# A change to a kernel

A Trainium2 kernel in raw Bass. Each change is traced through the code before it is run; then its result is given, and at the end why.

## The inputs

From the reference program:

~~~python
kernel_name = 'mk_decoder_postln_d2_seqx_r8_8a0f2f'
~~~

The reference program's inputs, by name, type and shape:

~~~text
x: float32 [16, 64, 256]
ctx_2048: float32 [16, 64, 256]
mask_BxS2_ik0: int32 [16, 64]
L0_attn_Wq: float32 [256, 256]
L0_attn_Wk: float32 [64, 256]
L0_attn_Wv: float32 [64, 256]
L0_attn_memory: float32 [64, 64]
L0_attn_memory_norm: float32 [64, 1]
L0_attn_memory_weight: float32 [1]
L0_xattn_Wq: float32 [64, 64]
L0_xattn_bq: float32 [64]
L0_xattn_Wk: float32 [64, 64]
L0_xattn_bk: float32 [64]
L0_xattn_Wv: float32 [64, 64]
L0_xattn_bv: float32 [64]
L0_xattn_Wo: float32 [64, 64]
L0_xattn_bo: float32 [64]
L0_ffn_rw1: float32 [256, 128]
L0_ffn_rw2: float32 [128, 8]
L0_ffn_w1: float32 [8, 256, 1024]
L0_ffn_b1: float32 [8, 1024]
L0_ffn_w2: float32 [8, 1024, 256]
L0_ffn_b2: float32 [8, 256]
L1_attn_Wq: float32 [256, 256]
L1_attn_Wk: float32 [256, 256]
L1_attn_Wv: float32 [256, 256]
L1_attn_Wo: float32 [256, 256]
L1_attn_Wb: float32 [256, 16]
L1_xattn_Wq: float32 [256, 256]
L1_xattn_bq: float32 [256]
L1_xattn_Wk: float32 [256, 256]
L1_xattn_bk: float32 [256]
L1_xattn_Wv: float32 [256, 256]
L1_xattn_bv: float32 [256]
L1_xattn_Wo: float32 [256, 256]
L1_xattn_bo: float32 [256]
L1_xattn_ln_gamma: float32 [256]
L1_xattn_ln_beta: float32 [256]
L1_xattn_residual_scale: float32 []
L1_ffn_gate_weight: float32 [64, 256]
L1_ffn_inv_mapping: int32 [8, 8]
L1_ffn_mask_up_W: float32 [8, 256, 8]
L1_ffn_gate_W: float32 [8, 176, 256]
L1_ffn_gate_qa: float32 [8, 8, 8, 256]
L1_ffn_gate_qb: float32 [8, 8, 176, 8]
L1_ffn_gate_scale: float32 [8, 176]
L1_ffn_up_W: float32 [8, 176, 256]
L1_ffn_up_qa: float32 [8, 8, 8, 256]
L1_ffn_up_qb: float32 [8, 8, 176, 8]
L1_ffn_up_scale: float32 [8, 176]
L1_ffn_down_W: float32 [8, 256, 176]
L1_ffn_down_qa: float32 [8, 8, 8, 176]
L1_ffn_down_qb: float32 [8, 8, 256, 8]
L1_ffn_down_scale: float32 [8, 256]
L1_ffn_sh_gate_W: float32 [352, 256]
L1_ffn_sh_up_W: float32 [352, 256]
L1_ffn_sh_down_W: float32 [256, 352]
~~~

## The kernel

This version passes the check below. Parts that the changes do not touch are left out, as marked.

~~~python
from contextlib import ExitStack
import numpy as np
import concourse.bass as bass
from concourse import mybir
F32 = mybir.dt.float32
F16 = mybir.dt.float16
BF16 = mybir.dt.bfloat16
I32 = mybir.dt.int32
ALU = mybir.AluOpType
ACT = mybir.ActivationFunctionType
AX = mybir.AxisListType
P = 128
B, S, D = 16, 64, 256
NT = B * S // P
KC = D // P
XT_AFTER = (0, 2, 3, 4, 5)
BANK = 512
# ... lines 18 to 21 left out
E0, I0 = 8, 1024
# ... lines 23 to 31 left out
PACKS = {
    "consts": [("ident", P, (P,)), ("ones", P, (P,)), ("headmask0", P, (H0 // 2,)), ("headmask1", P, (8,)),
               ("angles", P, (2, D)), ("rep", P, (2, P)), ("rep_turned", P, (2, P)),
               ("lo_q", P, (1,)), ("lo_k", P, (1,)), ("selmax", P, (HX, P)),
               ("cos1", P, (DH1,)), ("sin1", P, (DH1,)), ("causal", P, (S,)), ("less_parity", P, (2,)), ("parity", P, (2,)), ("in_chunk", P, (1,)),
               ("reset8", P, (NT * E0,)), ("reset64", P, (NT * E1,)), ("row", P, (1,)),
               ("before", P, (P,)), ("full_tiles", P, (NT,)), ("tile_no", P, (ROW_TILES,))],
# ... lines 39 to 57 left out
    out, at = {}, 0
    for name, rows, shape in parts:
# ... lines 60 to 67 left out
    def __init__(self, sem, base=0, before=None):
        self.sem, self.n, self.base, self.before = sem, base, base, before
    def by(self, instruction):
        instruction.then_inc(self.sem, 1)
        self.n += 1
        return self.n
class Arena:
    def __init__(self, tensor, size):
        self.t, self.size, self.at = tensor, size, 0
# ... lines 77 to 98 left out
def build(nc, a):
    ctx = ExitStack()
    with ctx:
        def signal(name):
            return Signal(ctx.enter_context(nc.semaphore(name)))
        renamed = []
        def again(name, old, total):
            renamed.append((name, Signal(old.sem, total, old)))
            return renamed[-1][1]
        ARENA = 48000
        arena = Arena(ctx.enter_context(nc.sbuf_tensor("arena", [P, ARENA], F32)), ARENA)
        psum = ctx.enter_context(nc.psum_tensor("psum", [P, 8 * BANK], F32))
        def bank(i, n=1):
            return psum[:, i * BANK:(i + n) * BANK]
# ... lines 113 to 130 left out
        arena.at = keep
# ... lines 132 to 150 left out
        arena.at = both_at
# ... lines 152 to 159 left out
        elu_exp, elu_ready = signal("elu_exp"), signal("elu_ready")
        gate_exp, gate_ready, mem_ps, mem_read = (
            signal(n) for n in ("gate_exp", "gate_ready", "mem_ps", "mem_read"))
        s0_ps, s0_ready, t0_ps, pt0_ready, o0_ps, ov0_sb, ot0_ps, o0_read, xa_ready = (
            signal(n) for n in ("s0_ps", "s0_ready", "t0_ps", "pt0_ready", "o0_ps", "ov0_sb", "ot0_ps",
                                "o0_read", "xa_ready"))
        arena.at = keep
# ... lines 167 to 177 left out
        EARLY = range(6)
# ... lines 179 to 182 left out
        assert w2_at + len(EARLY) * IC0 * D <= both_at, (w2_at, both_at)
# ... lines 184 to 194 left out
        arena.at = keep
# ... lines 196 to 199 left out
        both = arena.take(E0, NT + 2)
# ... lines 201 to 203 left out
        marks = arena.take(NT, 2 * E0)
        earlier = arena.take(E0, NT + 2)
        active = arena.take(2 * E0)
        gates = arena.take(NT, E0)
        weight_c = arena.take(NT, 2 * E0)
# ... lines 209 to 226 left out
        ceb, ce4 = arena.take(D), arena.take(D)
# ... lines 228 to 231 left out
        wct = r1
        low0_at = arena.at
        assert low0_at <= w2_at - columns(PACKS["w_route0"])
        arena.at = w2_at
# ... lines 236 to 238 left out
        arena.at = w1_at
# ... lines 240 to 242 left out
        at = columns(PACKS["consts"][:[n for n, _, _ in PACKS["consts"]].index("angles")])
# ... lines 244 to 247 left out
        w12_in = {e: Signal(loaded[n].sem, 16) for e, n in ((6, "consts"), (7, "consts_late"))}
        b2_in = again("b2_in", gate_exp, 1)
# ... lines 250 to 252 left out
            signal(n) for n in ("r1_ps", "r1_sb", "lg_ps", "p_exp", "p_sub"))
        marks_ready, cnt_ps, wc_ready, wct_ps, wct_sb = (
            signal(n) for n in ("marks_ready", "cnt_ps", "wc_ready", "wct_ps", "wct_sb"))
        b1_gelu, ce_ps, b1_spread, ceb_sb, const_read = (
            signal(n) for n in ("b1_gelu", "ce_ps", "b1_spread", "ceb_sb", "const_read"))
        spots_ready = again("spots_ready", q_ps, 6)
        spots_ps = again("spots_ps", pt0_ready, B)
# ... lines 260 to 265 stand in the diff
        xst_sb = again("xst_sb", xa_ready, NT)
        up_ps = again("up_ps", t0_ps, B)
        hid_ready = again("hid_ready", ot0_ps, NT)
        down_ps = again("down_ps", s0_ps, B)
        ys_ready = signal("ys_ready")
        ys_out = [signal("ys_out_even"), signal("ys_out_odd")]
        back_in = [signal(f"back_in_{i}") for i in range(4)]
        w_a1_at = ARENA - columns(PACKS["w_attn1"])
        arena.at = w_a1_at
        w_a1 = arena.take(columns(PACKS["w_attn1"]))
        a1 = views(w_a1, PACKS["w_attn1"])
        arena.at = keep
# ... lines 278 to 280 left out
        arena.at = first1_at
        nd1, ti1 = arena.take(2, CH, CHUNKS * CH), arena.take(2, CH, CHUNKS * CH)
        arena.at = first1_at
# ... lines 284 to 294 left out
        arena.at = na1_at
        tst1, rm1 = arena.take(B * KC, CHUNKS * CH), arena.take(4, BANK)
# ... lines 297 to 300 left out
        arena.at = end1_at
# ... lines 302 to 323 left out
        g1_ps = again("g1_ps", ontx_ps, B)
        na_act = again("na_act", ontx_sb, B)
        na_dve = again("na_dve", otx_ps, B)
        gather_act = again("gather_act", yx_ps, B)
        gather_dve = again("gather_dve", yx_read, B)
        nd1_ps = again("nd1_ps", r1_ps, 2)
        nd1_sb = again("nd1_sb", r1_sb, 2)
# ... lines 331 to 338 stand in the diff
        ti1_ready = [signal(f"ti1_ready_{g}") for g in range(2)]
        ti1_out = [signal(f"ti1_out_{g}") for g in range(2)]
        tst1_in = [signal(f"tst1_in_{g}") for g in range(2)]
        arena.at = mid0_at
        k_kept = arena.take(KC, B * S)
        w_kv1 = arena.take(columns(PACKS["w_kv1"]))
        kv1 = views(w_kv1, PACKS["w_kv1"])
        assert arena.at <= w1_at
        arena.at = w2_at - columns(PACKS["w_route0"]) - 2 - B * P
        assert low0_at <= arena.at
        v_kept = arena.take(B, P)
        arena.at = w_a1_at - KC * B * S
# ... lines 351 to 365 left out
        arena.at = keep
        q5 = arena.take(KC, B * S)
        assert arena.at <= ft1_at
        arena.at = ft1_at
# ... lines 370 to 373 left out
        arena.at = xv1_at
# ... lines 375 to 391 left out
        arena.at = w_f1_at
        k5, v5 = arena.take(KC, B * S), arena.take(B, P)
        assert arena.at <= end1_at
        arena.at = w_f1_at
# ... lines 396 to 398 left out
        arena.at = keep
# ... lines 400 to 410 left out
        xe6 = arena.take(2, KC, BANK)
# ... lines 412 to 414 left out
        aw6 = arena.take(2, BANK)
        g6, h6 = arena.take(4, BANK), arena.take(2, BANK)
        ha6 = arena.take(2, BANK)
        qb6 = arena.take(2, P + TAILS)
        hs6 = arena.take(len(SHARED), BANK)
# ... lines 420 to 481 left out
        norm_no = {name: n for n, name in enumerate(NORM_PARTS)}
# ... lines 483 to 488 left out
        def _(sp):
            def fetch_expert(e, done):
                sp.dma_start(w2v[:, e, :, :], a["w2"][e]).then_inc(done.sem, 16)
            sp.dma_start(xt[:, :, 0:BANK], a["x_t"][:, :, 0:BANK]).then_inc(loaded["x"].sem, 16)
            sp.dma_start(w_a0, a["w_attn0"]).then_inc(loaded["w_attn0"].sem, 16)
            late = columns(PACKS["consts"][:[n for n, _, _ in PACKS["consts"]].index("selmax")])
# ... lines 495 to 497 left out
            sp.dma_start(xt[:, :, BANK:], a["x_t"][:, :, BANK:]).then_inc(loaded["x_late"].sem, 16)
            sp.dma_start(con[:, late:], a["consts"][:, late:]).then_inc(loaded["consts_late"].sem, 16)
            sp.dma_start(x, a["x"].rearrange("(j p) d -> p j d", p=P)).then_inc(loaded["x_rows"].sem, 16)
            sp.wait_ge(x_norm.sem, NT)
            sp.dma_start(w_r0, a["w_route0"]).then_inc(loaded["w_route0"].sem, 16)
            for e in EARLY:
# ... lines 504 to 510 stand in the diff
            b1_rows = a["w_route0"][:, b1_at:b1_at + E0 * IC0].rearrange("p (e c) -> p e c", c=IC0)
            def fetch_w1(r):
                e = sp.value_load(tile_e_i[0:1, r:r + 1], min_val=0, max_val=E0 - 1)
                if r >= 2:
                    sp.wait_ge(up_ps.sem, up_ps.base + 2 * (r - 1))
                sp.dma_start(w1_tile[:, r % 2, :, :], a["w1"][bass.ds(e, 1), :, :, :].rearrange("a p k i -> p (a k) i"))\
                  .then_inc(w1_in[r % 2].sem, 16)
# ... lines 518 to 590 left out
        def _(pool):
            def do(instruction, s=pool_step):
                pool.wait_ge(s.sem, s.by(instruction))
# ... lines 594 to 620 left out
            do(pool.tensor_copy(selm, c["selmax"]), selm_ready)
# ... lines 622 to 659 left out
            pool.tensor_copy(ident1, c["ident"])
# ... lines 661 to 667 left out
            do(pool.tensor_copy(spread1[0:32, :].rearrange("p (h i) -> p h i", i=CH), wide(c["ident"][0:32, 0:CH], 1, 8)))
            do(pool.tensor_copy(in_order1.rearrange("p (c i) -> p c i", i=CH),
                                c["ident"].rearrange("p (c w) -> p c w", c=CHUNKS)[:, :, 0:CH]), ti1_blank)
# ... lines 671 to 673 left out
            do(pool.tensor_copy(na1[96:P, 3, :, :].rearrange("p u (h i) -> p (u h) i", i=CH),
                                wide(c["ident"][96:P, 96:96 + CH], 1, B * KC * 8)), unit_pool)
            for w in range(3, 2 * NT):
                keys_by_head(w)
            pool.wait_ge(rest_ps.sem, rest_ps.base + 2 * 3 * GROUPS)
# ... lines 679 to 691 left out
            for i in range(4):
# ... lines 693 to 696 left out
                for r in range(2):
                    rows = slice(64 * r, 64 * r + 64)
# ... lines 699 to 708 left out
            for n in range(STEPS):
# ... lines 710 to 712 left out
                cols = slice(half * BANK, (half + 1) * BANK)
                for i, (kind, rows) in enumerate((("g", slice(0, P)), ("silu", slice(64, 64 + TAIL)))):
# ... lines 715 to 718 left out
        def _(pe):
            ident = c["ident"]
            def keep_clock(count, spare, eye=ident):
                for _ in range(count):
                    pe.matmul(bank(spare), eye, wide(eye, 1, BANK // P), start=True, stop=True)
            def turn_x(use, tiles=range(NT)):
                for j in tiles:
# ... lines 726 to 729 left out
                    for k in range(KC):
                        last = pe.transpose(bank(t % 2)[:, k * P:(k + 1) * P], x[:, j, k * P:(k + 1) * P], ident)
                    xt_ps.by(last)
            pe.wait_ge(loaded["w_attn0"].sem, 16)
            def project0(u):
# ... lines 735 to 738 left out
                for k in range(KC):
                    w = a0["wk"][:, k, :] if pair is None else a0["wq"][:, k, pair * P:(pair + 1) * P]
                    last = pe.matmul(bank(2 + u % 2), w, xt[:, k, n * BANK:(n + 1) * BANK],
# ... lines 742 to 766 left out
            def replicate(u):
# ... lines 768 to 772 left out
                for g in range(2):
                    for i, w in enumerate((c["rep"], c["rep_turned"])):
                        for p in range(2):
                            rows = slice(64 * p, 64 * p + 64)
                            last = pe.matmul(replicated(u, p)[:, g * D:(g + 1) * D], w[rows, g, :], qr[rows, u % 2, i, :],
                                             start=(i == 0), stop=(i == 1), tile_position=(64 * p, 0), skip_group_check=True)
# ... lines 779 to 792 left out
            def scores0(b):
# ... lines 794 to 796 left out
                for pair in range(2):
                    for r in range(2):
                        for e in range(2):
                            rows = slice(64 * e + 32 * r, 64 * e + 32 * r + 32)
                            last = pe.matmul(bank(2 * (b % 2) + r)[64 * e:64 * e + 64, pair * D:(pair + 1) * D],
                                             q0[rows, pair, b * S:(b + 1) * S],
                                             kb0[rows, b, :, :].rearrange("p h t -> p (h t)"), start=True, stop=True,
                                             tile_position=(64 * e + 32 * r, 64 * e), skip_group_check=True)
                s0_ps.by(last)
            def memory0(j):
                if j >= 4 and j % 2 == 0:
                    pe.wait_ge(mem_read.sem, j - 2)
                for pair in range(2):
                    for e in range(2):
                        rows = slice(64 * e, 64 * e + 64)
                        at = (j % 2) * 130 + pair * 65
                        last = pe.matmul(bank(2 + 4 * (j // 2 % 2) + e)[:, at:at + 65], sig0[rows, pair, j * P:(j + 1) * P],
                                         a0["mem"][rows, :], start=True, stop=True, tile_position=(64 * e, 0),
                                         skip_group_check=True)
                mem_ps.by(last)
            def turn_scores0(b):
# ... lines 818 to 820 left out
                for r in range(2):
                    for pair in range(2):
                        for n in range(2):
                            at = (2 * r + pair) * D + n * P
                            to = (2 * r + n) * D + pair * P
                            last = pe.transpose(bank(4, 2)[:, to:to + P], sm0[:, b % 2, at:at + P], ident)
                t0_ps.by(last)
            def values0(b):
# ... lines 829 to 833 left out
                for q in range(4):
                    last = pe.matmul(bank(6)[32 * q:32 * q + 32, (b % 2) * D:(b % 2 + 1) * D], vb0[:, b, q, :],
                                     pt0[:, b % 2, q, :], start=True, stop=True, tile_position=(0, 32 * q),
                                     skip_group_check=True)
                o0_ps.by(last)
            def turn_out0(j):
# ... lines 840 to 842 left out
                for g in range(NQ):
                    last = pe.transpose(bank(7)[:, g * P:(g + 1) * P], ov0[:, j % 2, g, :], ident)
# ... lines 845 to 864 left out
            pe.wait_ge(elu_ready.sem, 1)
# ... lines 866 to 887 left out
            keep_clock(4, 3)
            def head_rows(h):
                return 32 * (h % 4), 32 * (h % 4) + 32, h // 4
            def first_scores_x(u, tc):
# ... lines 892 to 895 left out
                last = pe.matmul(bank(u % 2)[:, tc * D:(tc + 1) * D], stack["q"][r0:r1, b, g, tc * P:(tc + 1) * P],
                                 stack["k"][r0:r1, b, g, :], start=True, stop=True, tile_position=(r0, 0))
# ... lines 898 to 907 left out
            def keys_by_queries(b, h, n, sc):
                r0, r1, g = head_rows(h)
                pe.matmul(bank(2 + 2 * (n % 2) + h % 2)[:, sc * D:(sc + 1) * D],
                          stack["k"][r0:r1, b, g, sc * P:(sc + 1) * P], stack["q"][r0:r1, b, g, :],
                          start=(sc == 0), stop=False, tile_position=(r0, 0), skip_group_check=True)
            def less_max(b, h, n):
                r0, _, _ = head_rows(h)
                return pe.matmul(bank(2 + 2 * (n % 2) + h % 2), selm[r0:r0 + 32, h, :],
                                 wide(nmtx[r0:r0 + 32, b % 2, :], 1, 2), start=False, stop=True,
                                 tile_position=(r0, 0), skip_group_check=True)
# ... lines 918 to 934 left out
            def values_x(b, g, sc):
# ... lines 936 to 942 left out
                for q in range(4):
                    last = pe.matmul(bank(6)[32 * q:32 * q + 32, 0:D], vx[:, b, sc, q, 32 * g:32 * g + 32],
                                     ptx[:, (n + q // 2) % 4, q % 2, sc, :], start=(g == 0 and sc == 0),
                                     stop=(g == 1 and sc == 1), tile_position=(0, 32 * q))
                if sc == 1:
                    pvx_done.by(last)
            def turn_out_x(b):
# ... lines 950 to 952 left out
                for tc in range(2):
                    last = pe.transpose(bank(7)[:, tc * P:(tc + 1) * P], otx[:, b % 2, tc * P:(tc + 1) * P], ident)
                otx_ps.by(last)
            def turn_back_x(b):
                pe.wait_ge(onx_ready.sem, b + 1)
                for tc in range(2):
                    last = pe.transpose(bank(7)[0:S, D + tc * P:D + (tc + 1) * P], onx[:, b % 2, tc, :], ident)
# ... lines 960 to 963 left out
            for u in range(NT, 2 * NT + 1):
                if u < 2 * NT:
                    project(u)
                if u == NT + 1:
                    keep_clock(1, 3)
                if u > NT:
                    replicate(u - 1)
            keep_clock(3, 3)
            pe.wait_ge(st_ready.sem, 4 * NT)
            pe.wait_ge(selm_ready.sem, 2)
            for u in range(2 * LEAD):
                for tc in range(2):
                    first_scores_x(u, tc)
                keep_clock(1, 5, ident16)
                if u == HX:
                    turn_max(0)
            for b in range(B + 1):
                for p in range(PAIRS):
# ... lines 982 to 989 left out
                    if b == B and p >= 1:
                        keep_clock(2, 5, ident16)
# ... lines 992 to 1003 left out
            def unseen(e):
                for ic in range(IC0):
                    q = ic % 4
                    last = pe.matmul(bank(3)[32 * q:32 * q + E0, 0:D], b1_cols[:, e, ic, :], w2v[:, e, ic, :],
                                     start=(e == 0 and ic == q), stop=(e == E0 - 1 and ic >= 4),
                                     tile_position=(0, 32 * q))
                if e == E0 - 1:
# ... lines 1011 to 1031 stand in the diff
                for n in range(2):
                    if r >= 1:
                        pe.wait_ge(hid_ready.sem, hid_ready.base + 2 * (r - 1) + n + 1)
                    for i in range(4):
                        features = slice((4 * n + i) * P, (4 * n + i + 1) * P)
                        for k in range(KC):
                            last = pe.matmul(bank(n)[:, i * P:(i + 1) * P],
# ... lines 1039 to 1051 left out
            keep_clock(2, 5)
            turn_x(1)
            pe.wait_ge(loaded["w_route0"].sem, 16)
            for n in range(2):
                pe.wait_ge(xt_sb.sem, 4 * n + 4)
                for k in range(KC):
                    last = pe.matmul(bank(2 + n), r0["rw1"][:, k, :], xt[:, k, n * BANK:(n + 1) * BANK],
# ... lines 1059 to 1065 left out
            pe.wait_ge(b1_spread.sem, 1)
            pe.wait_ge(w12_early.sem, 16 * len(EARLY))
            for e in range(3):
                unseen(e)
            pe.wait_ge(marks_ready.sem, 1)
            pe.matmul(bank(6)[:, 0:E0 * (NT + 1)], c["before"], both[:, :, 1:NT + 2], start=True, stop=False)
            pe.wait_ge(marks_ready.sem, 2)
# ... lines 1073 to 1107 stand in the diff
                n, m = u // 2 % 2, u % 2
                if u >= 4:
                    pe.wait_ge(xt_sb.sem, 2 * NT + 4 * n + 4)
                if u >= 2:
                    pe.wait_ge(kq5_sb.sem, u - 1)
                w, src = (kv1["wk"], ct5) if u < 4 else (x1["wq"], xt)
                for k in range(KC):
                    last = pe.matmul(bank(kq_bank(u)), w[:, k, m * P:(m + 1) * P],
                                     src[:, k, n * BANK:(n + 1) * BANK], start=(k == 0), stop=(k == KC - 1))
# ... lines 1117 to 1138 left out
            for j in range(NT):
# ... lines 1140 to 1147 left out
                for i in range(2):
                    for k in range(KC):
                        for n in range(CHUNKS):
                            at = k * B * S + (2 * j + i) * S + n * CH
                            pe.matmul(bank(3 + 2 * (j % 2))[32 * n:32 * n + 32, i * D:(i + 1) * D],
                                      xt_on[:, at:at + 32], a1["wvb"][:, k, 0:D], start=(k == 0), stop=(k == KC - 1),
                                      tile_position=(0, 32 * n))
# ... lines 1155 to 1158 left out
            def turn_heads1(j):
# ... lines 1160 to 1162 left out
                for half, parts in enumerate(((qk1[:, j, 0:D], kw1[:, j % 2, :]), (qk1[:, j, D:2 * D],))):
                    if j >= 1:
                        pe.wait_ge(ft_sb.sem, 2 * (j - 1) + half + 1)
                    for n, src in enumerate(parts):
                        for k in range(KC):
                            last = pe.transpose(bank(6 + half)[:, (2 * n + k) * P:(2 * n + k + 1) * P],
                                                src[:, k * P:(k + 1) * P], ident)
                    tr1_ps.by(last)
            def keys_by_keys(m):
# ... lines 1172 to 1180 left out
                for u in range(4):
                    b, k = 2 * m + u // 2, u % 2
                    at = slice(b * S, (b + 1) * S)
                    for r in range(4):
                        rows = slice(32 * r, 32 * r + 32)
                        last = pe.matmul(
# ... lines 1187 to 1189 left out
                            start=True, stop=True, tile_position=(32 * r, 0), skip_group_check=True)
                        if u == 3:
                            g1_ps.by(last)
            def turn_diagonal(g):
# ... lines 1194 to 1199 left out
                for i in range(CH):
                    last = pe.transpose(bank(4 * g + i // 4)[:, (i % 4) * P:(i % 4 + 1) * P],
                                        rows[:, g * P:(g + 1) * P, i], ident)
                    if i % 4 == 3:
                        nd1_ps.by(last)
            keep_clock(8, 0)
# ... lines 1206 to 1210 left out
            keep_clock(3, 6)
# ... lines 1212 to 1227 left out
            def turn_probs1(w):
# ... lines 1229 to 1231 left out
                for i in range(4):
                    last = pe.transpose(bank(7)[:, i * P:(i + 1) * P], sm1[:, w % 2, i * P:(i + 1) * P],
                                        ident)
                pt_ps.by(last)
            def rest_of_chunk(t):
# ... lines 1237 to 1244 left out
                rows = slice(0, 32 * (chunk + 1))
                for m in range(2):
                    n = 2 * t + m
                    if n >= 4:
                        pe.wait_ge(rm1_ready.sem, rm1_ready.base + n - 3)
# ... lines 1250 to 1253 left out
                    rest_ps.by(last)
            def solved_chunk(t):
# ... lines 1256 to 1261 left out
                for m in range(2):
                    pe.wait_ge(rm1_ready.sem, rm1_ready.base + 2 * t + m + 1)
                    for q in range(4):
                        u = UNITS * group + 4 * m + q
                        last = pe.matmul(bank(4 + t % 2)[32 * q:32 * q + CH, m * P:(m + 1) * P],
                                         tst1[:, u, chunk * CH:(chunk + 1) * CH],
                                         rm1[:, (2 * t + m) % 4, q * P:(q + 1) * P], start=True, stop=True,
                                         tile_position=(0, 32 * q))
                solve_ps.by(last)
            for w in range(EARLY_W):
                scores1(w)
                if w == 0:
                    keep_clock(16, 5)
                if w >= 1:
                    keep_clock(2, 5, ident1)
# ... lines 1277 to 1312 left out
            def turn_out1(j):
# ... lines 1314 to 1316 left out
                for k in range(KC):
                    last = pe.transpose(bank(2 + j % 2)[:, k * P:(k + 1) * P], on1[:, j % 2, k * P:(k + 1) * P],
                                        ident)
# ... lines 1320 to 1328 left out
            def scores5(j):
# ... lines 1330 to 1332 left out
                for i in range(2):
                    b = 2 * j + i
                    for k in range(KC):
                        for r in range(2):
                            for quad in range(4):
                                g, e = divmod(quad, 2)
                                rows, at = slice(32 * quad, 32 * quad + 32), ((i * KC + k) * 2 + r) * S
                                last = pe.matmul(bank(2 + 2 * (j % 2) + g)[64 * e:64 * e + 64, at:at + S],
                                                 kb5[rows, b, k, r, :], q5[rows, k, b * S:(b + 1) * S], start=True, stop=True,
                                                 tile_position=(32 * quad, 64 * e), skip_group_check=True)
# ... lines 1343 to 1352 left out
            def turn_out5(j):
# ... lines 1354 to 1356 left out
                for k in range(KC):
                    last = pe.transpose(bank(0)[:, k * P:(k + 1) * P], on5[:, j % 2, k * P:(k + 1) * P], ident)
# ... lines 1359 to 1390 left out
            for j in range(NT + 2):
# ... lines 1392 to 1398 left out
                if j == NT + 1:
                    keep_clock(3, 5)
                if j >= 2:
                    out5(j - 2)
            def gate_up(lhs_gate, lhs_up, c4, n):
                for i, w in enumerate((lhs_gate, lhs_up)):
# ... lines 1405 to 1408 left out
                    for k in range(KC):
                        last = pe.matmul(bank(v % 4)[0:SHARED[c4], :], w[:, k, c4 * P:c4 * P + SHARED[c4]],
                                         xt[:, k, n * BANK:(n + 1) * BANK], start=(k == 0), stop=(k == KC - 1))
                    sh_ps.by(last)
            def fuse_in(n):
# ... lines 1414 to 1417 left out
                cols = slice(half * BANK, (half + 1) * BANK)
                for k in range(KC):
                    bank_free(pe, (("x", k), n))
                for k in range(KC):
                    rows = slice(32 * k, 32 * k + KX)
# ... lines 1423 to 1451 left out
            def outputs(n):
# ... lines 1453 to 1456 left out
                for i in range(2):
                    for u in range(2):
                        cols = slice(u * D, (u + 1) * D)
# ... lines 1460 to 1471 left out
            keep_clock(6, 5)
# ... lines 1473 to 1480 left out
            def shared_down(n, tiles):
                pe.wait_ge(sh_h.sem, sh_h.base + len(SHARED) * (n + 1))
                for t in tiles:
                    for c4, rows in enumerate(SHARED):
# ... lines 1485 to 1491 left out
            for j in range(NT):
                last = pe.transpose(bank(6 + j // 4)[0:E1, (j % 4) * P:(j % 4 + 1) * P], prob6[:, j, :], ident)
# ... lines 1494 to 1505 left out
            for j in range(NT):
                last = pe.transpose(bank(6 + j // 4)[0:FX * KX + FX, (j % 4) * P:(j % 4 + 1) * P], mt6[:, j, :], ident)
# ... lines 1508 to 1528 left out
        def _(act):
            def do(instruction, s=act_step):
                act.wait_ge(s.sem, s.by(instruction))
            def copy_xt(use, tiles=range(NT)):
                for j in tiles:
                    t = (use - 1) * NT + j
                    act.wait_ge(xt_ps.sem, t + 1)
                    xt_sb.by(act.activation(xt[:, :, j * P:(j + 1) * P],
                                            bank(t % 2)[:, 0:D].rearrange("p (k n) -> p k n", k=KC), ACT.Copy))
# ... lines 1538 to 1540 left out
            def normalise_x(tiles):
                for j in tiles:
                    x_norm.by(act.activation(x[:, j, :], x[:, j, :], ACT.Identity, scale=rstd[:, j:j + 1],
                                             bias=shift[:, j:j + 1]))
            def keep_project0(u):
                n, pair = PROJECT0[u]
                act.wait_ge(q_ps.sem, u + 1)
                at = slice(n * BANK, (n + 1) * BANK)
                q_sb.by(act.activation(kt0[:, at] if pair is None else q0[:, pair, at], bank(2 + u % 2), ACT.Copy))
            def hi_part(u):
                for p in range(2):
# ... lines 1552 to 1554 left out
                    hi_ready.by(act.activation(hi16[:, u % 2, p, :], replicated(u, p), ACT.Copy))
            def keep_v0(i):
# ... lines 1557 to 1561 left out
                for r in range(2):
                    rows = slice(64 * r, 64 * r + 64)
# ... lines 1564 to 1583 left out
            for n in range(NT):
# ... lines 1585 to 1588 left out
                vx_sb.by(act.activation(dst, src.rearrange("p a (x h c) -> p a x h c", h=2, c=DHX), ACT.Copy))
# ... lines 1590 to 1595 left out
            def keep_values0(b):
# ... lines 1597 to 1601 left out
                ov0_sb.by(act.activation(ov0[:, b // 2 % 2, :, (b % 2) * S:(b % 2 + 1) * S],
                                         bank(6)[:, (b % 2) * D:(b % 2 + 1) * D].rearrange("p (g s) -> p g s", g=NQ), ACT.Copy))
# ... lines 1604 to 1613 left out
            def copy_max(b):
# ... lines 1615 to 1617 left out
                nmtx_sb.by(act.activation(nmtx[:, b % 2, :], bank(6).bitcast(BF16)[:, 2 * D:3 * D], ACT.Copy))
            def copy_out(b):
# ... lines 1620 to 1622 left out
                otx_sb.by(act.activation(otx[:, b % 2, :], bank(6)[:, 0:D], ACT.Copy))
            def copy_back(b):
# ... lines 1625 to 1627 left out
                ontx_sb.by(act.activation(ontx[0:S, b % 2, :], bank(7)[0:S, D:2 * D], ACT.Copy))
# ... lines 1629 to 1647 left out
            ln_sqrt("1b", NT - 1, NT)
            copy_xt(1, range(2, NT))
            act.wait_ge(loaded["w_route0"].sem, 16)
            b1_gelu.by(act.activation(b1g, r0["b1"], ACT.Gelu))
            for n in range(2):
                act.wait_ge(r1_ps.sem, n + 1)
# ... lines 1654 to 1663 stand in the diff
                for n in range(2):
                    act.wait_ge(up_ps.sem, up_ps.base + 2 * r + n + 1)
                    for i in range(4):
                        ic = 4 * n + i
                        last = act.activation(hidt[:, r % 2, ic * P:(ic + 1) * P], bank(n)[:, i * P:(i + 1) * P], ACT.Gelu,
                                              bias=b1_tile[:, r % 4, ic:ic + 1])
                    hid_ready.by(last)
            def keep_project5(u):
# ... lines 1672 to 1674 left out
                kq5_sb.by(act.activation(dst[:, m, n * BANK:(n + 1) * BANK], bank(kq_bank(u)), ACT.Identity,
# ... lines 1676 to 1678 left out
            for i in range(4):
                act.wait_ge(v5_ps.sem, i + 1)
                v5_sb.by(act.activation(v_kept[:, 4 * i:4 * i + 4, :].rearrange("p b x -> p (b x)"), bank(4 + i % 2), ACT.Copy))
# ... lines 1682 to 1686 left out
            for j in range(NT):
# ... lines 1688 to 1690 left out
                act.activation(qk1[:, j, :], bank(2 + 2 * (j % 2)), ACT.Copy)
# ... lines 1692 to 1702 left out
            def keep_products(m):
                for r in range(2):
                    act.wait_ge(g1_ps.sem, g1_ps.base + 4 * m + r + 1)
                    na_act.by(act.activation(
                        na1[:, :, 4 * m:4 * m + 4, 32 * r:32 * r + 32],
                        bank((4 * m + r) % 6).rearrange("p (c u x) -> p c u x", c=CHUNKS, u=4), ACT.Copy))
            def gather(g):
                act.wait_ge(na_act.sem, na_act.base + 2 * 4 * (g + 1))
                act.wait_ge(na_dve.sem, na_dve.base + 2 * 4 * (g + 1))
                gather_act.by(act.activation(na1[64:96, 0, g * CH:(g + 1) * CH, :], na1[64:96, 2, g * CH:(g + 1) * CH, :],
                                             ACT.Copy))
            for j in range(NT + 1):
                if j < NT:
                    act.wait_ge(tr1_ps.sem, 2 * j + 1)
                    act.activation(qt1[:, :, j * P:(j + 1) * P], bank(6)[:, 0:D].rearrange("p (k t) -> p k t", k=KC),
                                   ACT.Copy)
                    if j == 0:
                        act.wait_ge(pads_blank.sem, pads_blank.base + 2)
                    for k in range(KC):
                        last = act.activation(
                            kbt1[k][:, 2 * j:2 * j + 2, :, 0:CH].rearrange("p b c i -> p (b c) i"),
                            bank(6)[:, D + k * P:D + (k + 1) * P].rearrange("p (a i) -> p a i", i=CH), ACT.Copy)
# ... lines 1725 to 1736 left out
            for n in range(2 * CHUNKS):
                g, ib = divmod(n, CHUNKS)
                act.wait_ge(nd1_ps.sem, nd1_ps.base + n + 1)
                nd1_sb.by(act.activation(
                    nd1[:, g, :, :].rearrange("p j (c i) -> p i c j", c=CHUNKS)[:, 4 * ib:4 * ib + 4, :, :],
                    bank(n).rearrange("p (i c j) -> p i c j", i=4, c=CHUNKS)[:, :, :, 0:CH], ACT.Copy))
            for chunk in (1, 2):
# ... lines 1744 to 1747 left out
                rows = slice(32 * chunk, 32 * chunk + 32)
                unit_act.by(act.activation(na1[rows, chunk, :, :].rearrange("p u (h i) -> p (u h) i", i=CH),
                                           wide(c["ident"][rows, 32 * chunk:32 * chunk + CH], 1, B * KC * 8), ACT.Copy))
# ... lines 1751 to 1753 left out
            def keep_probs(w):
# ... lines 1755 to 1758 left out
                pt_sb.by(act.activation(pt1[:, w, :], bank(7), ACT.Copy))
            def keep_solved(t):
                chunk = t // GROUPS
                act.wait_ge(solve_ps.sem, solve_ps.base + t + 1)
                for q in range(3):
                    xv_act.by(act.activation(group_units(t, q)[32 * chunk:32 * chunk + CH],
                                             bank(4 + t % 2)[32 * q:32 * q + CH, 0:D].rearrange("p (m x) -> p m x", m=2),
                                             ACT.Copy))
# ... lines 1767 to 1778 left out
            for j in range(NT):
# ... lines 1780 to 1782 left out
                ot1_sb.by(act.activation(ot1[:, j % 2, :, :], bank(2 + j % 2)[:, 0:D]
                                         .rearrange("p (k t) -> p k t", k=KC), ACT.Copy))
# ... lines 1785 to 1794 left out
            def copy_out5(j):
# ... lines 1796 to 1798 left out
                ot5_sb.by(act.activation(ot5[:, j % 2, :, :], bank(0)[:, 0:D]
                                         .rearrange("p (k t) -> p k t", k=KC), ACT.Copy))
# ... lines 1801 to 1826 left out
            parts6 = list(enumerate(SHARED))
            shared_silu(0, parts6)
            for i in range(2):
                act.wait_ge(wd6_ps.sem, wd6_ps.base + i + 1)
                wd6_sb.by(act.activation(wd6[0:E1, i * BANK:(i + 1) * BANK], bank(6 + i)[0:E1, :], ACT.Copy))
# ... lines 1832 to 1834 left out
            for i in range(2):
                act.wait_ge(wt6_ps.sem, wt6_ps.base + i + 1)
                wt6_sb.by(act.activation(wt6[0:FX * KX + FX, i * BANK:(i + 1) * BANK], bank(6 + i)[0:FX * KX + FX, :],
                                         ACT.Copy))
            shared_silu(1, parts6[1:])
            for n in range(STEPS):
                for i, (kind, src, dst) in enumerate((("g", slice(0, P), slice(0, P)),
                                                      ("t", slice(0, TAIL), slice(64, 64 + TAIL)))):
# ... lines 1843 to 1849 left out
            def normalise_act(tiles):
                act.wait_ge(less_mean6.sem, less_mean6.base + tiles[0] // 4 + 1)
                for j in tiles:
# ... lines 1853 to 1858 left out
        def _(dve):
            def do(instruction, s=dve_step):
                dve.wait_ge(s.sem, s.by(instruction))
# ... lines 1862 to 1880 left out
            def normalise_tiles(tiles):
                for j in tiles:
# ... lines 1883 to 1943 left out
            for u in range(NT + 1):
# ... lines 1945 to 1948 left out
                if u == 7:
                    dve.wait_ge(elu_exp.sem, 1)
                    do(dve.tensor_scalar(sig0, sig0, 1.0, -1.0, ALU.min, ALU.add))
                    do(dve.tensor_tensor(out=sig0, in0=q0, in1=sig0, op=ALU.max), elu_ready)
# ... lines 1953 to 1993 left out
            def add_x(b):
                j, half = b // 2, slice(64 * (b % 2), 64 * (b % 2) + 64)
# ... lines 1996 to 2002 left out
            do(dve.tensor_copy(ident16, c["ident"]), selm_ready)
# ... lines 2004 to 2035 left out
            first3, second3, both3 = marks[:, :, 0:E0], marks[:, :, E0:2 * E0], both[:, :, 1:NT + 1].rearrange("p e j -> p j e")
# ... lines 2037 to 2052 left out
            dve.wait_ge(cnt_ps.sem, 1)
# ... lines 2054 to 2057 left out
            do(dve.tensor_tensor_scan(end0[:, 1:E0 + 1], c["ones"][:, 0:E0], tiles0, 0.0, ALU.mult, ALU.add))
            do(dve.scalar_tensor_tensor(out=place, in0=wide(end0[:, 0:E0], 1, NT), scalar=float(P),
                                        in1=ranks0[:, 0:NT, :], op0=ALU.mult, op1=ALU.add))
            do(dve.tensor_tensor(out=placed.rearrange("p j (s e) -> p j s e", s=2),
                                 in0=marks.rearrange("p j (s e) -> p j s e", s=2), in1=wide(place, 2, 2),
# ... lines 2063 to 2073 left out
            for half in range(2):
                mine = slice(half * NT, (half + 1) * NT)
# ... lines 2076 to 2093 left out
            dve.wait_ge(cnt_ps.sem, 2)
# ... lines 2095 to 2100 left out
            do(dve.tensor_tensor(out=weight_c[:, :, E0:2 * E0], in0=slot_a, in1=level0, op=ALU.add))
            do(dve.tensor_tensor(out=weight_c[:, :, 0:E0], in0=weight_c[:, :, E0:2 * E0], in1=gates,
                                 op=ALU.subtract), wc_ready)
            dve.wait_ge(ce_ps.sem, 1)
            do(dve.tensor_copy(ce4, bank(3)[:, 0:D]), ce4_sb)
            def copy_rows(r):
                dve.wait_ge(xst_ps.sem, xst_ps.base + r + 1)
                if r >= 2:
                    dve.wait_ge(up_ps.sem, up_ps.base + 2 * (r - 1))
# ... lines 2110 to 2123 stand in the diff
                        dve.wait_ge(ys_out[r % 2].sem, ys_out[r % 2].base + 16 * (r // 2 - 1))
                    ys_ready.by(dve.tensor_copy(ys[:, r % 2, :], bank(4 + r % 2)[:, 0:D]))
            for n in range(4):
                dve.wait_ge(back_in[n].sem, 32)
                for slot in range(2):
                    for j in (2 * n, 2 * n + 1):
# ... lines 2130 to 2174 left out
            def gather(g):
                dve.wait_ge(na_act.sem, na_act.base + 2 * 4 * (g + 1))
                units = slice(g * CH, (g + 1) * CH)
                for chunk in (1, 3):
                    rows = slice(32 * chunk, 32 * chunk + 32)
# ... lines 2180 to 2205 left out
            def own_heads(t):
                for m in range(2):
                    n = 2 * t + m
                    dve.wait_ge(rest_ps.sem, rest_ps.base + n + 1)
                    if n >= 4:
                        dve.wait_ge(solve_ps.sem, solve_ps.base + n // 2 - 1)
                    do(dve.tensor_tensor(out=rm1[:, n % 4, :].rearrange("p (u h v) -> p u h v", u=4, h=8),
                                         in0=bank(n % 4).rearrange("p (u h v) -> p u h v", u=4, h=8),
                                         in1=wide(wide(c["headmask1"], 2, DH1), 1, 4), op=ALU.mult), rm1_ready)
# ... lines 2215 to 2388 left out
            def inputs6(n):
                f, half = n // 2, n % 2
                for k in range(KC):
# ... lines 2392 to 2394 left out
                    do(dve.tensor_tensor(out=xe6[:, half, k, :], in0=bank(ring[("x", k), n] % 4),
                                         in1=xt[:, k, half * BANK:(half + 1) * BANK], op=ALU.add), mid_dve)
# ... lines 2397 to 2404 left out
            def hidden6(n, i):
                kind, src, rows = (("u", slice(0, P), P), ("t", slice(64, 64 + TAIL), TAIL))[i]
# ... lines 2407 to 2412 left out
            def ranks6(n):
# ... lines 2414 to 2417 left out
                do(dve.tensor_tensor(out=aw6[:, half, :], in0=bank(ring[("a", 0), n] % 4),
                                     in1=we6[:, f % BUFS, half * BANK:(half + 1) * BANK], op=ALU.mult), mid_dve)
            def down_ranks6(n):
                half = n % 2
                dve.wait_ge(mid_ps.sem, mid_ps.base + ring[("d", 0), n] + 1)
                for u in range(2):
                    cols, rows = slice(u * D, (u + 1) * D), slice(64 * u, 64 * u + 64)
                    last = dve.tensor_tensor(out=ha6[64:P, half, cols], in0=bank(ring[("d", 0), n] % 4)[rows, 0:D],
                                             in1=we6[rows, n // 2 % BUFS, half * BANK + u * D:half * BANK + (u + 1) * D],
# ... lines 2427 to 2459 left out
def constants():
# ... lines 2461 to 2463 left out
    k["ident"] = np.eye(P, dtype=n)
    k["ones"] = np.ones((P, P), n)
# ... lines 2466 to 2481 left out
    k["selmax"] = np.broadcast_to((r[:, None, None] % 32 == i(HX)[None, :, None]), (P, HX, P)).astype(n)
# ... lines 2483 to 2499 left out
    for name, rows, shape in parts:
# ... lines 2501 to 2503 left out
def chunks(w, rows=P):
# ... lines 2505 to 2507 left out
def kernel(**inputs):
# ... lines 2509 to 2533 left out
    w["b1"], w["b2"] = g["L0_ffn_b1"], g["L0_ffn_b2"]
# ... lines 2535 to 2588 left out
    for name, rows in (("rows", B * S), ("returned", 2 * B * S + ROW_TILES * P)):
# ... lines 2590 to 2595 left out
~~~

## The check

Each version is built for the chip and then run in the instruction-level simulator with its race detector on. The run must end, and the outputs must be finite and agree with the reference within bounds. A version can fail by a data race, a semaphore race, a deadlock, NaN or inf, wrong values, a read of memory that it has not written, or a refusal by the build. The simulator fills memory that was never written with NaN and refuses most reads of bytes that still belong to an earlier tile.

## Change 1, to the kernel above

~~~diff
--- before.py
+++ after.py
@@ -260,6 +260,7 @@
         ce4_sb = again("ce4_sb", ov0_sb, B)
         ce_sum = again("ce_sum", o0_ps, B)
         tiles_ready = again("tiles_ready", q_sb, 6)
+        const_ps = again("const_ps", elu_ready, 1)
         rows_out = signal("rows_out")
         xs_in = [signal("xs_in_even"), signal("xs_in_odd")]
         xst_ps = again("xst_ps", mem_ps, NT)
@@ -331,8 +332,8 @@
         ti1_blank = again("ti1_blank", lg_ps, 1)
         unit_act = again("unit_act", p_exp, 1)
         unit_pool = again("unit_pool", p_sub, 1)
-        rest_ps = again("rest_ps", wct_ps, 2)
-        rm1_ready = again("rm1_ready", wct_sb, 2)
+        rest_ps = again("rest_ps", wct_ps, 1)
+        rm1_ready = again("rm1_ready", wct_sb, 4)
         solve_ps = again("solve_ps", cnt_ps, 2)
         xv_act = again("xv_act", ce_ps, 1)
         xv_dve = again("xv_dve", ceb_sb, 1)
@@ -504,7 +505,8 @@
                 fetch_expert(e, w12_early)
             sp.wait_ge(x_norm.sem, 2 * NT)
             sp.dma_start(a["rows"].rearrange("(j p) d -> p j d", p=P), x).then_inc(rows_out.sem, 16)
-            sp.dma_start(ceb[E0:2 * E0, :], a["b2"]).then_inc(b2_in.sem, 16)
+            for q in range(4):
+                sp.dma_start(ceb[32 * q + E0:32 * q + 2 * E0, :], a["b2"]).then_inc(b2_in.sem, 16)
             for e in range(len(EARLY), E0):
                 fetch_expert(e, w12_in[e])
             b1_at = columns(PACKS["w_route0"][:2])
@@ -1011,21 +1013,26 @@
                     ce_ps.by(last)
             def sum_unseen():
                 pe.wait_ge(ce4_sb.sem, ce4_sb.base + 1)
-                ce_sum.by(pe.matmul(bank(2)[0:E0, 0:D], c["selmax"][:, 0:E0, 0], ce4, start=True, stop=True))
+                for q in range(4):
+                    last = pe.matmul(bank(2)[32 * q:32 * q + E0, 0:D], c["selmax"][:, 0:E0, 0], ce4, start=True, stop=True,
+                                     tile_position=(0, 32 * q))
+                ce_sum.by(last)
             def turn_rows(r):
                 pe.wait_ge(xs_in[r % 2].sem, xs_in[r % 2].base + 16 * (r // 2 + 1))
                 if r >= 2:
                     pe.wait_ge(xst_sb.sem, xst_sb.base + r - 1)
-                if r == 2:
-                    pe.wait_ge(ceb_sb.sem, 1)
-                if 4 <= r < NT + 4:
-                    pe.wait_ge(const_read.sem, r - 3)
                 for k in range(KC):
                     last = pe.transpose(bank(6 + r % 2)[:, k * P:(k + 1) * P], xs[:, r % 2, k * P:(k + 1) * P], ident)
-                if 2 <= r <= NT + 1:
-                    last = pe.matmul(bank(6 + r % 2)[:, D:2 * D], wct[0:2 * E0, (r - 2) * P:(r - 1) * P], ceb[0:2 * E0, :],
-                                     start=True, stop=True)
                 xst_ps.by(last)
+            def const_rows(half):
+                pe.wait_ge(ceb_sb.sem, 1)
+                if half:
+                    pe.wait_ge(const_read.sem, 2)
+                for q in range(4):
+                    rows, b, at = slice(32 * q, 32 * q + 2 * E0), (2, 3, 6, 7)[q], (0, 0, D, D)[q]
+                    last = pe.matmul(bank(b)[:, at:at + D], wct[rows, half * P:(half + 1) * P], ceb[rows, :], start=True,
+                                     stop=True, tile_position=(32 * q, 0))
+                const_ps.by(last)
             def up(r):
                 pe.wait_ge(w1_in[r % 2].sem, w1_in[r % 2].base + 32 * (r // 2 + 1))
                 pe.wait_ge(xst_sb.sem, xst_sb.base + r + 1)
@@ -1073,35 +1080,40 @@
             cnt_ps.by(pe.matmul(bank(6)[:, 0:E0 * (NT + 1)], c["ones"], earlier[:, :, 0:NT + 1], start=False, stop=True))
             for e in EARLY[3:]:
                 unseen(e)
+            for j in range(NT):
+                last = pe.matmul(bank(5)[:, 0:2 * E0], c["ones"], marks[:, j, :], start=(j == 0), stop=(j == NT - 1))
+            cnt_ps.by(last)
+            pe.wait_ge(w12_in[6].sem, w12_in[6].base + 16)
+            unseen(6)
             for half in range(2):
                 pe.wait_ge(lanes_ready.sem, half + 1)
                 for n in range(half * NT, (half + 1) * NT):
                     last = pe.matmul(bank(4)[:, 0:ROW_TILES], in_lane[:, n, :], in_tile[:, n, :], start=(n == 0),
                                      stop=(n == 2 * NT - 1))
             spots_ps.by(last)
-            for j in range(NT):
-                last = pe.matmul(bank(5)[:, 0:2 * E0], c["ones"], marks[:, j, :], start=(j == 0), stop=(j == NT - 1))
-            cnt_ps.by(last)
-            for e in range(len(EARLY), E0):
-                pe.wait_ge(w12_in[e].sem, w12_in[e].base + 16)
-                unseen(e)
+            pe.wait_ge(w12_in[7].sem, w12_in[7].base + 16)
+            unseen(7)
+            keep_clock(2, 7)
             pe.wait_ge(wc_ready.sem, 1)
             for i in range(2):
-                for t in range(4):
-                    last = pe.transpose(bank(i)[0:2 * E0, t * P:(t + 1) * P], weight_c[:, 4 * i + t, :], ident)
-                wct_ps.by(last)
+                for q in range(4):
+                    last = pe.matmul(bank(0)[32 * q:32 * q + 2 * E0, i * P:(i + 1) * P], weight_c[:, 4 * i + q, :], ident,
+                                     start=True, stop=True, tile_position=(0, 32 * q))
+            wct_ps.by(last)
             pe.wait_ge(tiles_ready.sem, tiles_ready.base + 1)
-            pe.wait_ge(b2_in.sem, b2_in.base + 16)
+            pe.wait_ge(b2_in.sem, b2_in.base + 64)
             turn_rows(0)
             for r in range(ROW_TILES + 1):
                 if r + 1 < ROW_TILES:
                     turn_rows(r + 1)
                 if r == 0:
-                    pe.wait_ge(wct_sb.sem, 2)
+                    pe.wait_ge(wct_sb.sem, 4)
                 if r < ROW_TILES:
                     up(r)
                 if r == 0:
                     sum_unseen()
+                if r in (2, 4):
+                    const_rows(r // 2 - 1)
                 if r >= 1:
                     down(r - 1)
             def project5(u):
@@ -1654,10 +1666,10 @@
                 r1_sb.by(act.activation(r1[:, n * BANK:(n + 1) * BANK], bank(2 + n), ACT.Gelu))
             act.wait_ge(p_sub.sem, 1)
             p_exp.by(act.activation(prob, prob, ACT.Exp))
-            for i in range(2):
-                act.wait_ge(wct_ps.sem, i + 1)
-                wct_sb.by(act.activation(wct[0:2 * E0, i * BANK:(i + 1) * BANK], bank(i)[0:2 * E0, :],
-                                         ACT.Copy))
+            act.wait_ge(wct_ps.sem, 1)
+            for q in range(4):
+                rows = slice(32 * q, 32 * q + 2 * E0)
+                wct_sb.by(act.activation(wct[rows, 0:2 * P], bank(0)[rows, 0:2 * P], ACT.Copy))
             for r in range(ROW_TILES):
                 if r >= 2:
                     act.wait_ge(down_ps.sem, down_ps.base + r - 1)
@@ -2110,14 +2122,22 @@
                 xst_sb.by(dve.tensor_copy(xst[:, r % 2, :, :].rearrange("p k t -> p (k t)"), bank(6 + r % 2)[:, 0:D]))
                 if r == 1:
                     dve.wait_ge(ce_sum.sem, ce_sum.base + 1)
-                    do(dve.tensor_copy(ceb[0:E0, :], bank(2)[0:E0, 0:D]), ceb_sb)
-                if 2 <= r <= NT + 1:
-                    const_read.by(dve.tensor_tensor(out=x[:, r - 2, :], in0=bank(6 + r % 2)[:, D:2 * D],
-                                                    in1=x[:, r - 2, :], op=ALU.add))
+                    for q in range(4):
+                        last = dve.tensor_copy(ceb[32 * q:32 * q + E0, :], bank(2)[32 * q:32 * q + E0, 0:D])
+                    do(last, ceb_sb)
+            def add_const(half):
+                dve.wait_ge(const_ps.sem, const_ps.base + half + 1)
+                for i, at in enumerate((0, D)):
+                    tiles = slice(4 * half + 2 * i, 4 * half + 2 * i + 2)
+                    const_read.by(dve.tensor_tensor(
+                        out=x[:, tiles, :], in0=bank((2, 6)[i], 2).rearrange("p (t c) -> p t c", t=2)[:, :, at:at + D],
+                        in1=x[:, tiles, :], op=ALU.add))
             copy_rows(0)
             for r in range(ROW_TILES + 2):
                 if r + 1 < ROW_TILES:
                     copy_rows(r + 1)
+                if r in (2, 4):
+                    add_const(r // 2 - 1)
                 if r >= 2:
                     dve.wait_ge(down_ps.sem, down_ps.base + r - 1)
                     if r >= 4:
~~~

### Trace

1. Hunks in order.
 - `const_ps` renames `elu_ready` at base 1.
 - The `rest_ps` and `rm1_ready` bases become 1 and 4.
 - SP loads `b2` into four row groups of `ceb`, and `b2_in` gains 64.
 - `sum_unseen` writes four column tiles of bank 2.
 - `turn_rows` loses its `ceb_sb` and `const_read` waits and its matmul. `const_rows(half)` writes banks 2, 3 (columns 0:256) and 6, 7 (columns 256:512).
 - The PE count matmuls on bank 5 move earlier. `unseen(6)` precedes the spots, and `keep_clock(2, 7)` is added. The `weight_c` turn becomes eight tiled matmuls into bank 0.
 - ACT copies `wct` in four pieces.
 - DVE fills `ceb` with four copies, and `add_const(half)` replaces the eight adds.

2. Semaphore totals. `wct_ps.by(last)` now fires once and `wct_sb.by` four times. ACT waits for 1 and PE for 4, and the new bases are 1 and 4. `elu_ready` is raised once by DVE. PE passes `pe.wait_ge(elu_ready.sem, 1)` long before it raises `const_ps` to 2 and 3. DVE waits for base+half+1, that is 2 and 3. `b2_in` waits for the full 64 of four DMAs, so no partial count satisfies it. Any other users of `const_read`, now totalling 4, are not printed.

3. Are the values right? For i, q, `weight_c[:, 4 * i + q, :]` times the identity lands in bank 0 rows 32q..32q+15, columns 128i..128i+127. ACT copies the same rows, columns 0:256. `const_rows(half)` takes columns half*128 and rows 32q, so it serves tile 4*half+q. Its outputs go to banks 2, 3, 6, 7 at columns 0, 0, 256, 256. `add_const` with i=0 reads banks 2 and 3 at 0 for tiles 4*half and +1. With i=1 it reads banks 6 and 7 at 256 for +2 and +3. The mapping agrees. `ceb` rows 32q..+7 come from bank 2, and rows 32q+8..+15 from `b2`. All 16 contraction rows are written before use.

4. Are the tiles legal? The `wct` and `sum_unseen` matmuls use row position 0 and column tiles 0/32/64/96, matching the output partitions. `const_rows` uses row tiles 32q, each with its own bank. The Trainium skill's PSUM page says different row tiles may not write one bank together, and four separate banks avoid that. Each output is 256 fp32 columns or fewer. DVE takes one PSUM input plus `x` from SBUF, which is allowed.

5. Moved reads. `unseen(6)` still waits on `w12_in[6]`, and `unseen(7)` on `w12_in[7]`. SP issues both fetches before it needs the tile table, so moving `unseen(6)` before the spots closes no cycle. The bank 5 count is raised by `cnt_ps.by(last)`, and DVE's `dve.wait_ge(cnt_ps.sem, 2)` sees the same second increment. Bank 0 was last read by the `xt` copies. PE waited for `xt_sb` up to 8 before the router matmuls. Bank 7's last readers before `keep_clock(2, 7)` belong to the earlier attention, in lines only partly printed.

6. `wct` aliases `r1`, and its new rows reach 112. The logits that read `r1` precede `wc_ready` through the routing chain, so the copies follow them. The four `ceb` copies raise only the last; DVE is strict FIFO, so one increment covers them.

7. Is there a deadlock? At r=2 PE runs turn_rows(3), up(2), const_rows(0), down(1). Up(2) needs copy 2 (`xst_sb` +3) and ACT's r=1 hidden tiles, both obtainable. DVE at r=2 runs copy_rows(3), then add_const(0), whose signal comes after up(2). At r=4 const_rows(1) needs `const_read` 2, from add_const(0), with copy_rows(5) and add_const(1) behind it. No cycle is visible.

8. Banks 2 and 3 in `const_rows(0)`: `ceb_sb` ≥ 1 follows DVE's read of bank 2. That read follows `ce4_sb`, hence the read of bank 3. For half 1, `const_read` ≥ 2 covers both adds. These two banks are closed.

9. Bank 7 in `const_rows(0)`. DVE's copy_rows(3) reads `bank(6 + r % 2)[:, 0:D]`, which is bank 7, columns 0:256, after `xst_ps` +4. PE's q=3 matmul writes bank 7, columns 256:512. What holds it until copy 3 is done? Up(2) waits for `xst_sb` +3, copies 0 to 2 only. Copy 3 is awaited by up(3), one trip later. `ceb_sb` comes from copy_rows(1). No wait orders the matmul against copy 3. The bytes differ, but the bank and all quadrants are shared.

10. The other direction. At r=3 PE runs turn_rows(4) into bank 6, columns 0:256, waiting only for `xs_in` and `xst_sb` +3. DVE's second add of add_const(0) reads banks 6 and 7 at 256:512. Between const_rows(0) and turn_rows(4) stands down(1). It waits for earlier hidden tiles, and likely none of its hidden wait lines covers this new read. Turn_rows(5) into bank 7 waits for `xst_sb` +4, copy 3, which DVE issues before the add, so this wait by itself also leaves the add open. Turn_rows(6) waits for copy 4, behind add_const(0), and is safe from that add.

11. Half 1 repeats both. Up(4) waits for copy 4 while const_rows(1) writes bank 7 under copy_rows(5). Turn_rows(6) at r=5 writes bank 6 under add_const(1).

12. Did the old code guard the bank rather than the bytes? Its `if 4 <= r < NT + 4: pe.wait_ge(const_read.sem, r - 3)` ran to r=11, while the constant matmul stopped at r=9. At r=10 and 11 only columns 0:256 were written, so those waits protected only against a same-bank read of the other half. The Trainium skill's PSUM page says a TensorE write with a VectorE access in one bank and quadrant collides even on disjoint columns, and asks for semaphores by bank. The change removes exactly that guard.

13. Could timing hide it? Up(2) issues sixteen matmuls after turn_rows(3), and copy 3 is short, so on many schedules they do not coincide. Down(1) may likewise cover the adds. That is luck of duration, not an order; a detector that judges order by bank reports it, one judging by bytes would not.

14. Weighing: values, totals, tiles and progress hold. The fault found is the unordered sharing of banks 6 and 7, first met between copy_rows(3) and const_rows(0). The forecast is a race of the PSUM bank kind. The remaining doubt is whether the detector works by bank when the columns are disjoint.

Verdict before the run: it fails with a data race (chance of passing: 41 in 100).

### Result

The version failed with a data race.

~~~text
PsumBankConflict: PSUM bank conflict (core 0): PE WRITE(psum) and the earlier DVE READ(psum) both use PSUM bank 7, partitions 0-31, and nothing orders them: the earlier instruction is DVE instruction #429 and engine PE is only synchronized with DVE instructions through #428.
Prior Instruction I-11054 : DVE TensorCopy wait:S[t0_ps]>=20 out=[dt.float32@arena_set+13924:[[48000, 128], [1, 256]]] in=[dt.float32@psum_set+3584:[[4096, 128], [1, 256]]]  update:S[xa_ready]++1
Current Instruction I-3859 :  PE Matmult out=[dt.float32@psum_set+3840:[[4096, 128], [1, 256]]] in=[dt.float32@arena_set+4620612:[[48000, 16], [1, 256]], dt.float32@arena_set+4617388:[[48000, 16], [1, 128]]] start_tensor_calc=True stop_tensor_calc=True tile_size=(32, 128) tile_position=(96, 0)  update:S[elu_ready]++1
~~~

## Trying a fix

Step 9 found it: bank 7 is read by copy_rows(3) (DVE #429) while the q=3 matmul of const_rows(0) writes it, and PE is synchronized only through #428. Steps 10 and 11 name the same slip in half 1 and in turn_rows(4) and turn_rows(6) under add_const.

~~~diff
--- before.py
+++ after.py
@@ -1022,4 +1022,6 @@
                 if r >= 2:
                     pe.wait_ge(xst_sb.sem, xst_sb.base + r - 1)
+                if r in (4, 6):
+                    pe.wait_ge(const_read.sem, r - 2)
                 for k in range(KC):
                     last = pe.transpose(bank(6 + r % 2)[:, k * P:(k + 1) * P], xs[:, r % 2, k * P:(k + 1) * P], ident)
@@ -1027,4 +1029,5 @@
             def const_rows(half):
                 pe.wait_ge(ceb_sb.sem, 1)
+                pe.wait_ge(xst_sb.sem, xst_sb.base + 2 * half + 4)
                 if half:
                     pe.wait_ge(const_read.sem, 2)
~~~

The xst_sb waits of +4 and +6 put copies 3 and 5 before each half's writes. The const_read waits of 2 and 4 put both adds before turn_rows(4) and turn_rows(6). Each awaited DVE instruction needs only PE work issued earlier, so no printed cycle arises. The doubt that remains is an unprinted user of const_read, whose total is now 4, or a later fault hidden by this one. Chance of passing: 82 in 100.

The patched version passed the check.

The run confirms that both `xst_sb` and `const_read` waits order the shared banks without a deadlock. It tested them together, not singly, and not on a chip. The patch cures the fault. It gives up the overlap of the constant matmuls with copies 3 and 5, and of turns 4 and 6 with the adds, and PE's instructions behind these waits are held as well. The old `if half:` wait is now redundant, since `turn_rows(4)` already waits for 2.

## Why change 1 failed

The Trainium skill's PSUM page orders two engines by bank and quadrant, not by bytes. In the kernel before the change the constant matmul followed `turn_rows(r)`'s own transposes into the same bank, so `xst_sb.base + r - 1` covered the last earlier copy from it.

On a chip the page gives an error and wrong or dropped data if both accesses overlap. The sixteen matmuls of `up(2)` stand between `turn_rows(3)`, which releases copy 3, and the constant matmuls, so harm depends on timing; not run.

The trace in hindsight. The forecast was right. Step 9 decided it, with the reported pair: copy 3 against the q=3 matmul in bank 7.

The result settles step 14's doubt: disjoint columns of one bank are reported. Steps 10 and 11 named a second fault, transposes into bank 6 under the adds. The message does not show it; the patched version orders it with `if r in (4, 6)`, which no run tested alone.

Step 10's word that `turn_rows(5)` "also leaves the add open" rests on left-out waits in `down(2)`, and its remark on `down(1)` rests on left-out lines too. Step 5 on bank 7 before `keep_clock(2, 7)` used partly printed lines. Step 12's lost `const_read` guard concerns the second fault; the reported pair was formerly held by the `xst_sb` wait. The pass also shows that no left-out wait on `const_read` needs more than its new total of 4.

To carry over. When a PSUM write moves out of the routine whose wait covered it, list every access by another engine to the quadrants of that bank that it writes, other columns included, and count whether the waits before the write reach the newest of them. Do the same for the next write into those quadrants against the new reads.
